# A change to a kernel

A Trainium2 kernel in Tile for eight cores. Each change is traced through the code before it is run; then its result is given, and at the end why.

## The inputs

From the reference program:

~~~python
kernel_name = 'mk_metaformer_d1_conv_nchw512_r4_e4b340'
~~~

The reference program's inputs, by name, type and shape, before any split over the cores:

~~~text
x: bfloat16 [16, 128, 32, 32]
L0_conv_Wq: bfloat16 [8, 128, 16]
L0_conv_Wk: bfloat16 [8, 128, 16]
L0_conv_Wv: bfloat16 [8, 128, 16]
L0_conv_Wproj: bfloat16 [128, 128]
L0_conv_bproj: bfloat16 [128]
L0_ffn_w_gating: bfloat16 [128, 16]
L0_ffn_w1: bfloat16 [16, 128, 512]
L0_ffn_w2: bfloat16 [16, 512, 128]
~~~

## The kernel

This version passes the check below.

~~~python
import numpy as np
import concourse.bass as bass
from concourse import mybir
F32 = mybir.dt.float32
BF = mybir.dt.bfloat16
U32 = mybir.dt.uint32
ALU = mybir.AluOpType
ACTF = mybir.ActivationFunctionType
AX = mybir.AxisListType
def input_shard_spec():
    return {"x": (("core_a", "core_b", "hbm"), None, None, None)}
def _consts():
    import ml_dtypes
    k = np.arange(128)
    ident = np.eye(128)
    upper = (k[:, None] < k[None, :]).astype(np.float32)
    ones = np.ones((128, 128))
    sel = (k[:, None] == 32 * (k[None, :] // 32) + 16).astype(np.float32)
    iota = np.tile(np.arange(256)[None, :], (128, 1))
    cb = np.concatenate([ident, upper, ones, sel, iota], axis=1).astype(ml_dtypes.bfloat16)
    ebase = np.tile(256.0 * np.arange(16)[None, :], (128, 1))
    kb = (k % 32 == 16).astype(np.float32)[:, None]
    mhalf = np.full((128, 8), -0.5)
    cf = np.concatenate([ebase, kb, mhalf], axis=1).astype(np.float32)
    return cb, cf
def kernel(tc, ins, outs):
    nc = tc.nc
    out = outs[0]
    x = ins["x"]
    cbn, cfn = _consts()
    cb_d = nc.inline_tensor(cbn, name="cbn")
    cf_d = nc.inline_tensor(cfn, name="cfn")
    from contextlib import ExitStack
    with ExitStack() as es:
        cp = es.enter_context(tc.sbuf_pool(name="const", bufs=1))
        bp = es.enter_context(tc.sbuf_pool(name="batch", bufs=2))
        pp = es.enter_context(tc.sbuf_pool(name="pexp", bufs=3))
        wp = es.enter_context(tc.sbuf_pool(name="work", bufs=2))
        dp = es.enter_context(tc.tile_pool(name="dram", bufs=1, space=bass.MemoryType.DRAM))
        psS = es.enter_context(tc.psum_pool(name="psS", bufs=2))
        psO = es.enter_context(tc.psum_pool(name="psO", bufs=2))
        psM = es.enter_context(tc.psum_pool(name="psM", bufs=2))
        X = [bp.tile([128, 1024], BF, name="X") for _ in range(2)]
        cb = cp.tile([128, 768], BF, name="cb")
        cf = cp.tile([128, 25], F32, name="cf")
        wst = cp.tile([128, 3, 8, 16], BF, name="wst")
        wqk = cp.tile([128, 2, 8, 32], BF, name="wqk")
        wpr = cp.tile([128, 2, 128], BF, name="wpr")
        wgb = cp.tile([128, 16], BF, name="wgb")
        w1 = cp.tile([128, 16, 512], BF, name="w1")
        w2 = cp.tile([128, 16, 4, 128], BF, name="w2")
        wgf = cp.tile([128, 16], F32, name="wgf")
        zrow = cp.tile([128, 128], BF, name="zrow")
        wsum = cp.tile([128, 16], F32, name="wsum")
        nc.gpsimd.memset(wqk[:], 0.0)
        nc.gpsimd.memset(wpr[:], 0.0)
        nc.gpsimd.memset(zrow[:], 0.0)
        for hh in range(2):
            nc.sync.dma_start(out=X[0][:, hh * 512:(hh + 1) * 512], in_=x[0].rearrange("c h w -> c (h w)")[:, hh * 512:(hh + 1) * 512])
        nc.scalar.dma_start(out=cb[:], in_=cb_d[:])
        for i, n in enumerate(("L0_conv_Wq", "L0_conv_Wk", "L0_conv_Wv")):
            (nc.scalar, nc.sync, nc.sync)[i].dma_start(out=wst[:, i], in_=ins[n].rearrange("h c d -> c h d"))
        nc.scalar.dma_start(out=cf[:], in_=cf_d[:])
        nc.sync.dma_start(out=X[1][:], in_=x[1].rearrange("c h w -> c (h w)"))
        nc.sync.dma_start(out=wgb[:], in_=ins["L0_ffn_w_gating"][:, :])
        for hg in range(2):
            for h in range(4):
                r = (hg * 4 + h) * 16
                nc.sync.dma_start(out=wpr[32 * h:32 * h + 16, hg, :], in_=ins["L0_conv_Wproj"][r:r + 16, :])
        nc.sync.dma_start(out=wpr[16:17, 0, :], in_=ins["L0_conv_bproj"][None, :])
        ident, upper, ones, sel, iota = (cb[:, 0:128], cb[:, 128:256], cb[:, 256:384], cb[:, 384:512], cb[:, 512:768])
        ebase, kb, mhalf = cf[:, 0:16], cf[:, 16:17], cf[:, 17:25]
        nc.gpsimd.tensor_copy(wqk[:, :, :, 0:16], wst[:, 0:2])
        nc.gpsimd.tensor_copy(wgf[:], wgb[:])
        nc.scalar.preload_act_table_set("natural_log_exp_and_others")
        def late_loads(after):
            for hh in range(2):
                d = nc.sync.dma_start(out=w1[:, hh * 8:hh * 8 + 8], in_=ins["L0_ffn_w1"][hh * 8:hh * 8 + 8].rearrange("e d h -> d e h"))
                tc.add_manual_dep(d.ins, after.ins.name, mybir.DependencyInfo(mybir.DependencyClass.Sync, mybir.DependencyReason.DATA), reason="late")
            for hh in range(2):
                d = nc.sync.dma_start(out=w2[:, hh * 8:hh * 8 + 8], in_=ins["L0_ffn_w2"][hh * 8:hh * 8 + 8].rearrange("e (p t) d -> p e t d", t=4))
                tc.add_manual_dep(d.ins, after.ins.name, mybir.DependencyInfo(mybir.DependencyClass.Sync, mybir.DependencyReason.DATA), reason="late")
        vaug = []
        for b in range(2):
            va = bp.tile([128, 8, 8, 32], BF, name="vaug")
            (nc.vector if b == 0 else nc.gpsimd).memset(va[:, :, :, 16:32], 1.0)
            vaug.append(va)
        def mtile(shape, dt, name="m"):
            return psM.tile(shape, dt, name="m")
        qT, kT, XT = [None, None], [None, None], [None, None]
        def rstd_of(mv, n, eps, name, use_act):
            ve = wp.tile([128, n], F32, name=name + "v")
            nc.vector.tensor_scalar(out=ve[:], in0=mv[:, :, 1], scalar1=eps, scalar2=None, op0=ALU.add)
            rs = wp.tile([128, n], F32, name=name + "r")
            if use_act:
                nc.scalar.activation(out=rs[:], in_=ve[:], func=ACTF.Ln)
                nc.scalar.activation(out=rs[:], in_=rs[:], func=ACTF.Exp, scale=-0.5)
            else:
                nc.gpsimd.tensor_tensor(out=rs[:], in0=ve[:], in1=mhalf[:, 0:n], op=ALU.pow)
            return rs
        def prologue(b):
            def pt(dt, name):
                t = psS.tile([128, 2, 512], F32, name="s")
                return t
            tp = mtile([128, 1024], BF)
            for j in range(8):
                nc.tensor.transpose(tp[:, j * 128:(j + 1) * 128], X[b][:, j * 128:(j + 1) * 128], ident)
            XT[b] = bp.tile([128, 8, 128], BF, name="XT")
            nc.vector.tensor_copy(XT[b][:].rearrange("p j c -> p (j c)"), tp[:])
            st = wp.tile([128, 8, 6], F32, name="st")
            mv = wp.tile([128, 8, 2], F32, name="mv")
            for j in range(8):
                nc.vector.bn_stats(out=st[:, j, :], in_=XT[b][:, j, :])
                nc.vector.bn_aggr(out=mv[:, j, :], in_=st[:, j, :])
            rs = rstd_of(mv, 8, 1e-6, "p", b == 0)
            xs = bp.tile([128, 8, 128], BF, name="xs")
            for j in range(8):
                nc.vector.tensor_scalar(out=xs[:, j, :], in0=XT[b][:, j, :], scalar1=mv[:, j, 0:1], scalar2=rs[:, j:j + 1], op0=ALU.subtract, op1=ALU.mult)
            xsf = xs[:].rearrange("p j c -> p (j c)")
            qT[b] = bp.tile([128, 2, 1024], BF, name="qT")
            kT[b] = bp.tile([128, 2, 1024], BF, name="kT")
            for hg in range(2):
                for which in range(2):
                    for c in range(2):
                        ps = mtile([128, 512], F32)
                        nc.tensor.matmul(ps[:], lhsT=wqk[:, which, hg * 4:hg * 4 + 4, :].rearrange("p h d -> p (h d)"), rhs=xsf[:, c * 512:(c + 1) * 512], start=True, stop=True)
                        if which == 0:
                            nc.vector.tensor_scalar(out=qT[b][:, hg, c * 512:(c + 1) * 512], in0=ps[:], scalar1=0.25, scalar2=None, op0=ALU.mult)
                        else:
                            nc.vector.tensor_scalar(out=kT[b][:, hg, c * 512:(c + 1) * 512], in0=ps[:], scalar1=kb, scalar2=None, op0=ALU.add)
            for jj in range(2):
                ps = mtile([128, 4, 8, 16], F32)
                for j in range(4):
                    nc.tensor.matmul(ps[:, j].rearrange("p h d -> p (h d)"), lhsT=xs[:, jj * 4 + j, :], rhs=wst[:, 2].rearrange("p h d -> p (h d)"), start=True, stop=True)
                nc.vector.tensor_copy(vaug[b][:, jj * 4:jj * 4 + 4, :, 0:16], ps[:])
        On = {}
        x1T, x1c, tn, lg, mv2, rs2 = {}, {}, {}, {}, {}, {}
        def norm_o(b, tcn, hg, ops):
            osb = wp.tile([128, 512], BF, name="osb")
            nc.vector.tensor_copy(osb[:], ops[:])
            den = mtile([128, 512], F32)
            nc.tensor.matmul(den[:], lhsT=sel, rhs=osb[:], start=True, stop=True)
            o = wp.tile([128, 512], BF, name="On%d" % hg)
            rc = wp.tile([128, 512], F32, name="rc")
            nc.vector.reciprocal(rc[:], den[:])
            nc.vector.tensor_tensor(out=o[:], in0=osb[:], in1=rc[:], op=ALU.mult)
            On[b, tcn, hg] = o
        def post(b, tcn):
            if tcn == 0:
                x1T[b] = bp.tile([128, 8, 128], F32, name="x1T")
                x1c[b] = bp.tile([128, 1024], F32, name="x1c")
                tn[b] = bp.tile([128, 8, 128], BF, name="tn")
                lg[b] = bp.tile([128, 8, 16], F32, name="lg")
                mv2[b] = bp.tile([128, 8, 2], F32, name="mv2")
                rs2[b] = bp.tile([128, 8], F32, name="rs2")
            o = [On[b, tcn, 0], On[b, tcn, 1]]
            j0 = tcn * 4
            pa = mtile([128, 512], F32)
            for hg in range(2):
                nc.tensor.matmul(pa[:], lhsT=wpr[:, hg, :], rhs=o[hg][:], start=(hg == 0), stop=(hg == 1))
            nc.vector.tensor_tensor(out=x1T[b][:, j0:j0 + 4, :].rearrange("p j c -> p (j c)"), in0=pa[:], in1=XT[b][:, j0:j0 + 4, :].rearrange("p j c -> p (j c)"), op=ALU.add)
            pb = mtile([128, 4, 128], F32)
            for j in range(4):
                for hg in range(2):
                    nc.tensor.matmul(pb[:, j, :], lhsT=o[hg][:, j * 128:(j + 1) * 128], rhs=wpr[:, hg, :], start=(hg == 0), stop=(hg == 1))
            nc.vector.tensor_tensor(out=x1c[b][:, tcn * 512:(tcn + 1) * 512], in0=pb[:].rearrange("p j c -> p (j c)"), in1=X[b][:, tcn * 512:(tcn + 1) * 512], op=ALU.add)
            st = wp.tile([128, 4, 6], F32, name="st2")
            for j in range(4):
                nc.vector.bn_stats(out=st[:, j, :], in_=x1T[b][:, j0 + j, :])
                nc.vector.bn_aggr(out=mv2[b][:, j0 + j, :], in_=st[:, j, :])
            ve = wp.tile([128, 4], F32, name="ve2")
            nc.vector.tensor_scalar(out=ve[:], in0=mv2[b][:, j0:j0 + 4, 1], scalar1=1e-5, scalar2=None, op0=ALU.add)
            nc.gpsimd.tensor_tensor(out=rs2[b][:, j0:j0 + 4], in0=ve[:], in1=mhalf[:, 0:4], op=ALU.pow)
            for j in range(j0, j0 + 4):
                nc.vector.tensor_scalar(out=tn[b][:, j, :], in0=x1T[b][:, j, :], scalar1=mv2[b][:, j, 0:1], scalar2=rs2[b][:, j:j + 1], op0=ALU.subtract, op1=ALU.mult)
            pl = mtile([128, 4, 16], F32)
            for j in range(4):
                nc.tensor.matmul(pl[:, j, :], lhsT=x1c[b][:, (j0 + j) * 128:(j0 + j + 1) * 128], rhs=wgf[:], start=True, stop=True)
            nc.vector.tensor_copy(lg[b][:, j0:j0 + 4, :], pl[:])
        def bc(ap, shape):
            return ap.unsqueeze(2).to_broadcast(shape)
        def moe(b):
            S3 = [128, 8, 16]
            v = nc.vector
            mean = mv2[b][:, :, 0]
            t0 = wp.tile(S3, F32, name="g0")
            v.tensor_tensor(out=t0[:], in0=wsum[:].unsqueeze(1).to_broadcast(S3), in1=bc(mean, S3), op=ALU.mult)
            l2 = wp.tile(S3, F32, name="g1")
            v.tensor_tensor(out=l2[:], in0=lg[b][:], in1=t0[:], op=ALU.subtract)
            m1 = wp.tile([128, 8], F32, name="m1")
            v.tensor_reduce(out=m1[:], in_=l2[:], axis=AX.X, op=ALU.max)
            d = wp.tile(S3, F32, name="gd")
            v.tensor_tensor(out=d[:], in0=l2[:], in1=bc(m1[:], S3), op=ALU.subtract)
            mk = wp.tile([128, 8, 2, 16], BF, name="mk")
            v.tensor_scalar(out=mk[:, :, 0, :], in0=d[:], scalar1=0.0, scalar2=None, op0=ALU.is_ge)
            d2 = wp.tile(S3, F32, name="gd2")
            v.scalar_tensor_tensor(out=d2[:], in0=mk[:, :, 0, :], scalar=-1e30, in1=d[:], op0=ALU.mult, op1=ALU.add)
            m2 = wp.tile([128, 8], F32, name="m2")
            v.tensor_reduce(out=m2[:], in_=d2[:], axis=AX.X, op=ALU.max)
            v.tensor_tensor(out=mk[:, :, 1, :], in0=d2[:], in1=bc(m2[:], S3), op=ALU.is_ge)
            dr = wp.tile(S3, F32, name="gdr")
            v.tensor_tensor(out=dr[:], in0=d[:], in1=bc(rs2[b][:], S3), op=ALU.mult)
            ee = wp.tile(S3, F32, name="gee")
            nc.scalar.activation(out=ee[:], in_=dr[:], func=ACTF.Exp)
            m2r = wp.tile([128, 8], F32, name="m2r")
            v.tensor_tensor(out=m2r[:], in0=m2[:], in1=rs2[b][:], op=ALU.mult)
            e2 = wp.tile([128, 8], F32, name="e2")
            nc.scalar.activation(out=e2[:], in_=m2r[:], func=ACTF.Exp)
            z = wp.tile([128, 8], F32, name="z")
            v.tensor_reduce(out=z[:], in_=ee[:], axis=AX.X, op=ALU.add)
            dn = wp.tile([128, 8], F32, name="dn")
            v.scalar_tensor_tensor(out=dn[:], in0=z[:], scalar=1e-9, in1=e2[:], op0=ALU.mult, op1=ALU.add)
            v.tensor_scalar(out=dn[:], in0=dn[:], scalar1=1.0, scalar2=None, op0=ALU.add)
            gg = wp.tile([128, 2, 8], F32, name="gg")
            v.reciprocal(gg[:, 0, :], dn[:])
            v.tensor_tensor(out=gg[:, 1, :], in0=gg[:, 0, :], in1=e2[:], op=ALU.mult)
            pos = mtile([128, 9, 32], F32)
            v8 = mk[:].rearrange("p j k e -> p j (k e)")
            nc.tensor.matmul(pos[:, 0:8, :], lhsT=upper, rhs=v8, start=True, stop=False, skip_group_check=True)
            for j in range(7):
                n = 7 - j
                nc.tensor.matmul(pos[:, j + 1:8, :], lhsT=ones, rhs=v8[:, j, :].unsqueeze(1).to_broadcast([128, n, 32]), start=False, stop=(j == 6), skip_group_check=True)
            for j in range(8):
                nc.tensor.matmul(pos[:, 8, :], lhsT=ones, rhs=v8[:, j, :], start=False, stop=(j == 7), skip_group_check=True)
            pv = wp.tile([128, 9, 2, 16], F32, name="pv")
            v.tensor_copy(pv[:].rearrange("p j k e -> p j (k e)"), pos[:])
            cnt = wp.tile([128, 16], F32, name="cnt")
            v.tensor_scalar(out=cnt[:], in0=pv[:, 8, 0, :], scalar1=256.0, scalar2=None, op0=ALU.min)
            v.tensor_tensor(out=pv[:, 0:8, 1, :], in0=pv[:, 0:8, 1, :], in1=cnt[:].unsqueeze(1).to_broadcast(S3), op=ALU.add)
            pm = wp.tile([128, 2, 8, 16], F32, name="pm")
            for k in range(2):
                v.scalar_tensor_tensor(out=pm[:, k], in0=pv[:, 0:8, k, :], scalar=1.0, in1=mk[:, :, k, :], op0=ALU.add, op1=ALU.mult)
            pc = wp.tile(S3, F32, name="pc")
            v.tensor_tensor(out=pc[:], in0=pm[:, 0], in1=pm[:, 1], op=ALU.add)
            v.tensor_scalar(out=pc[:], in0=pc[:], scalar1=-1.0, scalar2=None, op0=ALU.add)
            gt = wp.tile([128, 2, 8, 16], F32, name="gt")
            for k in range(2):
                v.tensor_tensor(out=gt[:, k], in0=mk[:, :, k, :], in1=bc(gg[:, k, :], S3), op=ALU.mult)
            gs = wp.tile(S3, F32, name="gs")
            v.tensor_tensor(out=gs[:], in0=gt[:, 0], in1=gt[:, 1], op=ALU.add)
            ixf = wp.tile([128, 2, 8], F32, name="ixf")
            for k in range(2):
                q = wp.tile(S3, F32, name="ixa")
                v.tensor_scalar(out=q[:], in0=pv[:, 0:8, k, :], scalar1=255.5, scalar2=1e6, op0=ALU.is_ge, op1=ALU.mult)
                v.tensor_tensor(out=q[:], in0=q[:], in1=pv[:, 0:8, k, :], op=ALU.add)
                v.tensor_tensor(out=q[:], in0=q[:], in1=ebase.unsqueeze(1).to_broadcast(S3), op=ALU.add)
                v.tensor_tensor(out=q[:], in0=q[:], in1=mk[:, :, k, :], op=ALU.mult)
                v.tensor_reduce(out=ixf[:, k, :], in_=q[:], axis=AX.X, op=ALU.add)
            ix = wp.tile([128, 2, 8], U32, name="ix")
            v.tensor_scalar(out=ix[:], in0=ixf[:], scalar1=4096.0, scalar2=None, op0=ALU.min)
            yield
            eo_d = dp.tile([4224, 128], BF, name="eo%d" % b)
            nc.gpsimd.dma_start(out=eo_d[4096:4224, :], in_=zrow[:])
            xg = bp.tile([128, 16, 256], BF, name="xg")
            for ep in range(8):
                C = wp.tile([128, 8, 2, 256], BF, name="C")
                for j in range(8):
                    for i in range(2):
                        e = ep * 2 + i
                        v.tensor_scalar(out=C[:, j, i, :], in0=iota, scalar1=pc[:, j, e:e + 1], scalar2=gs[:, j, e:e + 1], op0=ALU.is_equal, op1=ALU.mult)
                    if j % 2 == 1:
                        yield
                ps = mtile([128, 512], F32)
                for j in range(8):
                    nc.tensor.matmul(ps[:], lhsT=tn[b][:, j, :], rhs=C[:, j].rearrange("p i c -> p (i c)"), start=(j == 0), stop=(j == 7))
                v.tensor_copy(xg[:, 2 * ep:2 * ep + 2, :].rearrange("p i c -> p (i c)"), ps[:])
                yield
                for i in range(2):
                    e = ep * 2 + i
                    hT = wp.tile([128, 4, 256], BF, name="hT")
                    for hh in range(2):
                        ph = mtile([128, 2, 256], F32)
                        for q in range(2):
                            h = hh * 2 + q
                            nc.tensor.matmul(ph[:, q, :], lhsT=w1[:, e].rearrange("p (c t) -> p t c", t=4)[:, h, :], rhs=xg[:, e, :], start=True, stop=True)
                        v.tensor_scalar(out=hT[:, 2 * hh:2 * hh + 2, :], in0=ph[:], scalar1=0.0, scalar2=None, op0=ALU.max)
                        yield
                    po = mtile([128, 2, 128], F32)
                    for s in range(2):
                        for h in range(4):
                            nc.tensor.matmul(po[:, s, :], lhsT=hT[:, h, s * 128:(s + 1) * 128], rhs=w2[:, e, h, :], start=(h == 0), stop=(h == 3))
                    eo = wp.tile([128, 2, 128], BF, name="eo")
                    v.tensor_copy(eo[:], po[:])
                    nc.sync.dma_start(out=eo_d[e * 256:(e + 1) * 256, :].rearrange("(s p) d -> p s d", p=128), in_=eo[:])
                    yield
            G = bp.tile([128, 8, 2, 128], BF, name="G")
            for j in range(8):
                for k in range(2):
                    nc.gpsimd.indirect_dma_start(out=G[:, j, k, :], out_offset=None, in_=eo_d[:], in_offset=bass.IndirectOffsetOnAxis(ap=ix[:, k, j:j + 1], axis=0))
                yield
            fin = bp.tile([128, 1024], BF, name="fin")
            for c in range(2):
                pf = mtile([128, 4, 128], F32)
                for j in range(4):
                    for k in range(2):
                        nc.tensor.matmul(pf[:, j, :], lhsT=G[:, c * 4 + j, k, :], rhs=ident, start=(k == 0), stop=(k == 1))
                v.tensor_tensor(out=fin[:, c * 512:(c + 1) * 512], in0=pf[:].rearrange("p j c -> p (j c)"), in1=x1c[b][:, c * 512:(c + 1) * 512], op=ALU.add)
                yield
            every = cp.tile([128, 8, 1024], BF, name="every")
            with tc.collective(replica_groups=[list(range(8))], shared_outs=[every[:]], sems=1) as cc:
                (recv,) = cc.sems
                cc.remote_dma_broadcast_einops(every[:], fin[:], remote_sem=recv, repeat="R p f -> S p R f")
                cc.wait_inc(recv, 16, acquire=[every[:]])
            nc.sync.dma_start(out=out.rearrange("(r b) c h w -> b c r (h w)", b=2)[b], in_=every[:])
            yield
        prologue(0)
        ws = mtile([128, 16], F32)
        onesf = cp.tile([128, 128], F32, name="onesf")
        nc.gpsimd.memset(onesf[:], 1.0)
        nc.tensor.matmul(ws[:], lhsT=onesf[:], rhs=wgf[:], start=True, stop=True)
        nc.vector.tensor_copy(wsum[:], ws[:])
        blocks = [(b, t, hg, s, h) for b in range(2) for t in range(2) for hg in range(2) for s in range(8) for h in range(4)]
        groups = [blocks[i:i + 2] for i in range(0, len(blocks), 2)]
        P = {}
        O = {}
        def emit_S(g):
            ps = psS.tile([128, 2, 512], F32, name="s")
            for i, (b, t, hg, s, h) in enumerate(groups[g]):
                nc.tensor.matmul(ps[:, i, :], lhsT=kT[b][32 * h:32 * h + 32, hg, s * 128:(s + 1) * 128], rhs=qT[b][32 * h:32 * h + 32, hg, t * 512:(t + 1) * 512], start=True, stop=True)
            n = len(groups[g])
            p = pp.tile([128, 2, 512], BF, name="P")
            a = nc.scalar.activation(out=p[:, 0:n, :], in_=ps[:, 0:n, :], func=ACTF.Exp)
            if g == 4:
                late_loads(a)
            P[g] = p
        def emit_AV(g):
            p = P.pop(g)
            for i, (b, t, hg, s, h) in enumerate(groups[g]):
                if s == 0 and h == 0:
                    O[b, t, hg] = psO.tile([128, 512], F32, name="o")
                o = O[b, t, hg]
                nc.tensor.matmul(o[32 * h:32 * h + 32, :], lhsT=vaug[b][:, s, hg * 4 + h, :], rhs=p[:, i, :], start=(s == 0), stop=(s == 7))
                if s == 7 and h == 3:
                    norm_o(b, t, hg, O.pop((b, t, hg)))
                    if hg == 1:
                        post(b, t)
        filler = iter(())
        ng = len(groups)
        emit_S(0)
        emit_S(1)
        for g in range(ng):
            if g + 2 < ng:
                emit_S(g + 2)
            emit_AV(g)
            if g == 6:
                prologue(1)
            if g == 66:
                filler = moe(0)
            for _ in range(2):
                next(filler, None)
        for _ in filler:
            pass
        for _ in moe(1):
            pass
~~~

## The check

Each version is built for the chip and then run in the instruction-level simulator with its race detector on. The run must end, and the outputs must be finite and agree with the reference within bounds. A version can fail by a data race, a semaphore race, a deadlock, NaN or inf, wrong values, a read of memory that it has not written, or a refusal by the build. The simulator fills memory that was never written with NaN and refuses most reads of bytes that still belong to an earlier tile. Tile gives a tile its slot at its first write; tiles of one tag take their slots in the order in which the code first writes them, while other ready work may be reordered; a deadlock over slots is found when the kernel is built.

## Change 1, to the kernel above

~~~diff
--- before.py
+++ after.py
@@ -37,9 +37,9 @@
         pp = es.enter_context(tc.sbuf_pool(name="pexp", bufs=3))
         wp = es.enter_context(tc.sbuf_pool(name="work", bufs=2))
         dp = es.enter_context(tc.tile_pool(name="dram", bufs=1, space=bass.MemoryType.DRAM))
-        psS = es.enter_context(tc.psum_pool(name="psS", bufs=2))
-        psO = es.enter_context(tc.psum_pool(name="psO", bufs=2))
-        psM = es.enter_context(tc.psum_pool(name="psM", bufs=2))
+        psS = es.enter_context(tc.psum_pool(name="psS", bufs=3))
+        psO = es.enter_context(tc.psum_pool(name="psO", bufs=1))
+        psM = es.enter_context(tc.psum_pool(name="psM", bufs=1))
         X = [bp.tile([128, 1024], BF, name="X") for _ in range(2)]
         cb = cp.tile([128, 768], BF, name="cb")
         cf = cp.tile([128, 25], F32, name="cf")
@@ -50,11 +50,9 @@
         w1 = cp.tile([128, 16, 512], BF, name="w1")
         w2 = cp.tile([128, 16, 4, 128], BF, name="w2")
         wgf = cp.tile([128, 16], F32, name="wgf")
-        zrow = cp.tile([128, 128], BF, name="zrow")
         wsum = cp.tile([128, 16], F32, name="wsum")
         nc.gpsimd.memset(wqk[:], 0.0)
         nc.gpsimd.memset(wpr[:], 0.0)
-        nc.gpsimd.memset(zrow[:], 0.0)
         for hh in range(2):
             nc.sync.dma_start(out=X[0][:, hh * 512:(hh + 1) * 512], in_=x[0].rearrange("c h w -> c (h w)")[:, hh * 512:(hh + 1) * 512])
         nc.scalar.dma_start(out=cb[:], in_=cb_d[:])
@@ -85,8 +83,20 @@
             va = bp.tile([128, 8, 8, 32], BF, name="vaug")
             (nc.vector if b == 0 else nc.gpsimd).memset(va[:, :, :, 16:32], 1.0)
             vaug.append(va)
-        def mtile(shape, dt, name="m"):
-            return psM.tile(shape, dt, name="m")
+        wide = [True]
+        def mtile(shape, dt):
+            if wide[0]:
+                n = 1
+                for v in shape[1:]:
+                    n *= v
+                t = psS.tile([128, 2048 if dt == BF else 1024], dt, name="s")
+                ap = t[:, 0:n]
+                if len(shape) == 3:
+                    ap = ap.rearrange("p (a b) -> p a b", a=shape[1])
+                elif len(shape) == 4:
+                    ap = ap.rearrange("p (a b c) -> p a b c", a=shape[1], b=shape[2])
+                return ap
+            return psM.tile(shape, dt, name="m")[:]
         qT, kT, XT = [None, None], [None, None], [None, None]
         def rstd_of(mv, n, eps, name, use_act):
             ve = wp.tile([128, n], F32, name=name + "v")
@@ -99,14 +109,14 @@
                 nc.gpsimd.tensor_tensor(out=rs[:], in0=ve[:], in1=mhalf[:, 0:n], op=ALU.pow)
             return rs
         def prologue(b):
-            def pt(dt, name):
-                t = psS.tile([128, 2, 512], F32, name="s")
-                return t
             tp = mtile([128, 1024], BF)
             for j in range(8):
                 nc.tensor.transpose(tp[:, j * 128:(j + 1) * 128], X[b][:, j * 128:(j + 1) * 128], ident)
+                if j == 3:
+                    yield 1
             XT[b] = bp.tile([128, 8, 128], BF, name="XT")
             nc.vector.tensor_copy(XT[b][:].rearrange("p j c -> p (j c)"), tp[:])
+            yield
             st = wp.tile([128, 8, 6], F32, name="st")
             mv = wp.tile([128, 8, 2], F32, name="mv")
             for j in range(8):
@@ -128,16 +138,16 @@
                             nc.vector.tensor_scalar(out=qT[b][:, hg, c * 512:(c + 1) * 512], in0=ps[:], scalar1=0.25, scalar2=None, op0=ALU.mult)
                         else:
                             nc.vector.tensor_scalar(out=kT[b][:, hg, c * 512:(c + 1) * 512], in0=ps[:], scalar1=kb, scalar2=None, op0=ALU.add)
+                        yield
             for jj in range(2):
                 ps = mtile([128, 4, 8, 16], F32)
                 for j in range(4):
                     nc.tensor.matmul(ps[:, j].rearrange("p h d -> p (h d)"), lhsT=xs[:, jj * 4 + j, :], rhs=wst[:, 2].rearrange("p h d -> p (h d)"), start=True, stop=True)
                 nc.vector.tensor_copy(vaug[b][:, jj * 4:jj * 4 + 4, :, 0:16], ps[:])
+                yield
         On = {}
         x1T, x1c, tn, lg, mv2, rs2 = {}, {}, {}, {}, {}, {}
-        def norm_o(b, tcn, hg, ops):
-            osb = wp.tile([128, 512], BF, name="osb")
-            nc.vector.tensor_copy(osb[:], ops[:])
+        def norm_o(b, tcn, hg, osb):
             den = mtile([128, 512], F32)
             nc.tensor.matmul(den[:], lhsT=sel, rhs=osb[:], start=True, stop=True)
             o = wp.tile([128, 512], BF, name="On%d" % hg)
@@ -145,6 +155,7 @@
             nc.vector.reciprocal(rc[:], den[:])
             nc.vector.tensor_tensor(out=o[:], in0=osb[:], in1=rc[:], op=ALU.mult)
             On[b, tcn, hg] = o
+            yield
         def post(b, tcn):
             if tcn == 0:
                 x1T[b] = bp.tile([128, 8, 128], F32, name="x1T")
@@ -159,11 +170,15 @@
             for hg in range(2):
                 nc.tensor.matmul(pa[:], lhsT=wpr[:, hg, :], rhs=o[hg][:], start=(hg == 0), stop=(hg == 1))
             nc.vector.tensor_tensor(out=x1T[b][:, j0:j0 + 4, :].rearrange("p j c -> p (j c)"), in0=pa[:], in1=XT[b][:, j0:j0 + 4, :].rearrange("p j c -> p (j c)"), op=ALU.add)
+            yield
             pb = mtile([128, 4, 128], F32)
             for j in range(4):
                 for hg in range(2):
                     nc.tensor.matmul(pb[:, j, :], lhsT=o[hg][:, j * 128:(j + 1) * 128], rhs=wpr[:, hg, :], start=(hg == 0), stop=(hg == 1))
+                if j == 1:
+                    yield 1
             nc.vector.tensor_tensor(out=x1c[b][:, tcn * 512:(tcn + 1) * 512], in0=pb[:].rearrange("p j c -> p (j c)"), in1=X[b][:, tcn * 512:(tcn + 1) * 512], op=ALU.add)
+            yield
             st = wp.tile([128, 4, 6], F32, name="st2")
             for j in range(4):
                 nc.vector.bn_stats(out=st[:, j, :], in_=x1T[b][:, j0 + j, :])
@@ -175,8 +190,11 @@
                 nc.vector.tensor_scalar(out=tn[b][:, j, :], in0=x1T[b][:, j, :], scalar1=mv2[b][:, j, 0:1], scalar2=rs2[b][:, j:j + 1], op0=ALU.subtract, op1=ALU.mult)
             pl = mtile([128, 4, 16], F32)
             for j in range(4):
+                if j == 2:
+                    yield 1
                 nc.tensor.matmul(pl[:, j, :], lhsT=x1c[b][:, (j0 + j) * 128:(j0 + j + 1) * 128], rhs=wgf[:], start=True, stop=True)
             nc.vector.tensor_copy(lg[b][:, j0:j0 + 4, :], pl[:])
+            yield
         def bc(ap, shape):
             return ap.unsqueeze(2).to_broadcast(shape)
         def moe(b):
@@ -249,40 +267,70 @@
             ix = wp.tile([128, 2, 8], U32, name="ix")
             v.tensor_scalar(out=ix[:], in0=ixf[:], scalar1=4096.0, scalar2=None, op0=ALU.min)
             yield
-            eo_d = dp.tile([4224, 128], BF, name="eo%d" % b)
-            nc.gpsimd.dma_start(out=eo_d[4096:4224, :], in_=zrow[:])
+            eo_d = eo_ds[b]
             xg = bp.tile([128, 16, 256], BF, name="xg")
+            if b == 0:
+                xi_d = xi_ds[b]
+                scs = []
+                for k in range(2):
+                    for j in range(8):
+                        tg = wp.tile([128, 128], BF, name="tg", bufs=4)
+                        v.tensor_scalar(out=tg[:], in0=tn[b][:, j, :], scalar1=gg[:, k, j:j + 1], scalar2=None, op0=ALU.mult)
+                        d = nc.gpsimd.indirect_dma_start(out=xi_d[0:4096, :], out_offset=bass.IndirectOffsetOnAxis(ap=ix[:, k, j:j + 1], axis=0), in_=tg[:], in_offset=None, bounds_check=4095, oob_is_err=False)
+                        for q in scs:
+                            tc.declare_no_dep(d.ins, q.ins, reason="scatters write distinct rows")
+                        scs.append(d)
+                    yield
             for ep in range(8):
-                C = wp.tile([128, 8, 2, 256], BF, name="C")
-                for j in range(8):
-                    for i in range(2):
-                        e = ep * 2 + i
-                        v.tensor_scalar(out=C[:, j, i, :], in0=iota, scalar1=pc[:, j, e:e + 1], scalar2=gs[:, j, e:e + 1], op0=ALU.is_equal, op1=ALU.mult)
-                    if j % 2 == 1:
-                        yield
-                ps = mtile([128, 512], F32)
-                for j in range(8):
-                    nc.tensor.matmul(ps[:], lhsT=tn[b][:, j, :], rhs=C[:, j].rearrange("p i c -> p (i c)"), start=(j == 0), stop=(j == 7))
-                v.tensor_copy(xg[:, 2 * ep:2 * ep + 2, :].rearrange("p i c -> p (i c)"), ps[:])
-                yield
+                if b == 0:
+                    xr = wp.tile([128, 2, 2, 128], BF, name="xr", bufs=3)
+                    d = nc.sync.dma_start(out=xr[:].rearrange("p e s d -> p (e s) d"), in_=xi_d[ep * 512:(ep + 1) * 512, :].rearrange("(q p) d -> p q d", p=128))
+                    for q in scs:
+                        tc.add_manual_dep(d.ins, q.ins.name, mybir.DependencyInfo(mybir.DependencyClass.Sync, mybir.DependencyReason.DATA), reason="scattered rows")
+                    ps = mtile([128, 512], BF)
+                    for q in range(4):
+                        nc.tensor.transpose(ps[:, q * 128:(q + 1) * 128], xr[:, q // 2, q % 2, :], ident)
+                    v.tensor_copy(xg[:, 2 * ep:2 * ep + 2, :].rearrange("p i c -> p (i c)"), ps[:])
+                    yield
+                else:
+                    C = wp.tile([128, 8, 2, 256], BF, name="C")
+                    for j in range(8):
+                        for i in range(2):
+                            e = ep * 2 + i
+                            v.tensor_scalar(out=C[:, j, i, :], in0=iota, scalar1=pc[:, j, e:e + 1], scalar2=gs[:, j, e:e + 1], op0=ALU.is_equal, op1=ALU.mult)
+                    ps = mtile([128, 512], F32)
+                    for j in range(8):
+                        nc.tensor.matmul(ps[:], lhsT=tn[b][:, j, :], rhs=C[:, j].rearrange("p i c -> p (i c)"), start=(j == 0), stop=(j == 7))
+                    nc.scalar.activation(out=xg[:, 2 * ep:2 * ep + 2, :].rearrange("p i c -> p (i c)"), in_=ps[:], func=ACTF.Copy)
+                    yield
+            for ep in range(8):
+                hTs = []
                 for i in range(2):
                     e = ep * 2 + i
-                    hT = wp.tile([128, 4, 256], BF, name="hT")
+                    hT = wp.tile([128, 4, 256], BF, name="hT", bufs=4)
+                    hTs.append(hT)
                     for hh in range(2):
                         ph = mtile([128, 2, 256], F32)
                         for q in range(2):
                             h = hh * 2 + q
                             nc.tensor.matmul(ph[:, q, :], lhsT=w1[:, e].rearrange("p (c t) -> p t c", t=4)[:, h, :], rhs=xg[:, e, :], start=True, stop=True)
-                        v.tensor_scalar(out=hT[:, 2 * hh:2 * hh + 2, :], in0=ph[:], scalar1=0.0, scalar2=None, op0=ALU.max)
+                        if b == 1 and hh == 0:
+                            nc.scalar.activation(out=hT[:, 2 * hh:2 * hh + 2, :], in_=ph[:], func=ACTF.Relu)
+                        else:
+                            v.tensor_scalar(out=hT[:, 2 * hh:2 * hh + 2, :], in0=ph[:], scalar1=0.0, scalar2=None, op0=ALU.max)
                         yield
-                    po = mtile([128, 2, 128], F32)
-                    for s in range(2):
+                po = mtile([128, 4, 128], F32)
+                for i in range(2):
+                    e = ep * 2 + i
+                    for q in range(2):
                         for h in range(4):
-                            nc.tensor.matmul(po[:, s, :], lhsT=hT[:, h, s * 128:(s + 1) * 128], rhs=w2[:, e, h, :], start=(h == 0), stop=(h == 3))
-                    eo = wp.tile([128, 2, 128], BF, name="eo")
-                    v.tensor_copy(eo[:], po[:])
-                    nc.sync.dma_start(out=eo_d[e * 256:(e + 1) * 256, :].rearrange("(s p) d -> p s d", p=128), in_=eo[:])
-                    yield
+                            nc.tensor.matmul(po[:, 2 * i + q, :], lhsT=hTs[i][:, h, q * 128:(q + 1) * 128], rhs=w2[:, e, h, :], start=(h == 0), stop=(h == 3))
+                        if i == 0 or q == 0:
+                            yield 1
+                eo = wp.tile([128, 4, 128], BF, name="eo")
+                v.tensor_copy(eo[:], po[:])
+                nc.sync.dma_start(out=eo_d[ep * 512:(ep + 1) * 512, :].rearrange("(q p) d -> p q d", p=128), in_=eo[:])
+                yield
             G = bp.tile([128, 8, 2, 128], BF, name="G")
             for j in range(8):
                 for k in range(2):
@@ -303,8 +351,18 @@
                 cc.wait_inc(recv, 16, acquire=[every[:]])
             nc.sync.dma_start(out=out.rearrange("(r b) c h w -> b c r (h w)", b=2)[b], in_=every[:])
             yield
-        prologue(0)
+        for _ in prologue(0):
+            pass
         ws = mtile([128, 16], F32)
+        zbig = pp.tile([128, 16, 128], BF, name="zbig", bufs=1)
+        nc.gpsimd.memset(zbig[:], 0.0)
+        xi_ds, eo_ds = {}, {}
+        for b in range(2):
+            eo_ds[b] = dp.tile([4224, 128], BF, name="eo%d" % b)
+            nc.sync.dma_start(out=eo_ds[b][4096:4224, :], in_=zbig[:, 0, :])
+        xi_ds[0] = dp.tile([4096, 128], BF, name="xi0")
+        for q in range(2):
+            nc.sync.dma_start(out=xi_ds[0][q * 2048:(q + 1) * 2048, :].rearrange("(q p) d -> p q d", p=128), in_=zbig[:])
         onesf = cp.tile([128, 128], F32, name="onesf")
         nc.gpsimd.memset(onesf[:], 1.0)
         nc.tensor.matmul(ws[:], lhsT=onesf[:], rhs=wgf[:], start=True, stop=True)
@@ -331,24 +389,46 @@
                 o = O[b, t, hg]
                 nc.tensor.matmul(o[32 * h:32 * h + 32, :], lhsT=vaug[b][:, s, hg * 4 + h, :], rhs=p[:, i, :], start=(s == 0), stop=(s == 7))
                 if s == 7 and h == 3:
-                    norm_o(b, t, hg, O.pop((b, t, hg)))
+                    osb = wp.tile([128, 512], BF, name="osb")
+                    nc.vector.tensor_copy(osb[:], O.pop((b, t, hg))[:])
+                    front.append(norm_o(b, t, hg, osb))
                     if hg == 1:
-                        post(b, t)
-        filler = iter(())
+                        front.append(post(b, t))
+        from collections import deque
+        front, back = deque(), deque()
+        back.append(prologue(1))
+        held = [None]
+        def step():
+            for dq in ((held[0],) if held[0] else (front, back)):
+                while dq:
+                    try:
+                        held[0] = dq if next(dq[0]) else None
+                        return
+                    except StopIteration:
+                        dq.popleft()
         ng = len(groups)
-        emit_S(0)
-        emit_S(1)
-        for g in range(ng):
-            if g + 2 < ng:
-                emit_S(g + 2)
-            emit_AV(g)
-            if g == 6:
-                prologue(1)
-            if g == 66:
-                filler = moe(0)
-            for _ in range(2):
-                next(filler, None)
-        for _ in filler:
-            pass
+        wide[0] = False
+        with tc.manual_schedule(engines={mybir.EngineType.PE}):
+            emit_S(0)
+            emit_S(1)
+            emit_S(2)
+            for g in range(0, ng, 2):
+                if g > 0:
+                    emit_S(g + 2) if g + 2 < ng else None
+                if g + 3 < ng:
+                    emit_S(g + 3)
+                if g > 0:
+                    emit_AV(g - 1)
+                emit_AV(g)
+                step()
+                step()
+                if g == 66:
+                    back.append(moe(0))
+            emit_AV(ng - 1)
+        wide[0] = True
+        while front:
+            step()
         for _ in moe(1):
             pass
+        while back:
+            step()
~~~

### Trace

1. The hunks in order.
 - PSUM pools become psS 3, psO 1, psM 1.
 - `zrow` goes.
 - `mtile` now returns an AP, from psS tag "s" when `wide[0]` is set, otherwise from psM tag "m".
 - `prologue`, `norm_o` and `post` become generators; `yield 1` marks an open PSUM tile.
 - `moe(0)` builds `xg` by scattering rows into DRAM `xi0`, reloading and transposing. `moe(1)` keeps `C`.
 - The FFN uses `hT` bufs=4, a four-block `po`, and ACT Relu/Copy for b=1.
 - `zbig` zeroes `xi0` and the tail rows of both `eo` tensors.
 - The main loop goes two groups per trip, with PE under `manual_schedule` and `step()` driving the queues.

2. PSUM space. An "s" tile is 2·512·4 = 4096 B, two banks, so three take 6. psO takes 1 and psM 1, for 8 of 8. A wide BF tile is 2048·2 = 4096 B and a wide F32 tile 1024·4 = 4096 B, the same size. Every matmul output stays within one 2 KiB bank: `pos` uses 1152 B, `po` 4·128·4 = 2048 B. It fits exactly.

3. SBUF, bytes per partition, small tiles rounded to 32.
 - const: 1536+128+768+1024+512+32+16384+16384+64+64+512+16384 = 53792.
 - batch: 43616 each, including `xg` 8192 and `vaug`, `qT`, `kT`, `x1T`, `x1c`, `G` at 4096; doubled, 87232.
 - pexp: 3·2048 + 4096 = 10240.
 - work: two-slot tags sum to 23520 (`C` 8192, `eo` 1024, `rc` 2048, `On` 2048, `pv` 1152, the rest small), doubled 47040. `hT` 8192, `tg` 1024 and `xr` 3072 make 59328.
 - Total 210592. The Trainium skill's SBUF page gives about 208 KiB usable, 212992 B. About 2400 B remain: tight, but it fits.

4. Does the fixed PE order deadlock on P (3 slots) or "s" (3 slots)? First trip: S0, S1, S2, S3, AV0. S3 needs exp0 finished; exp3 needs P0 freed by AV0, and no PE instruction before AV0 needs exp3. Trip g=2: S4 needs exp1, S5 needs exp2, then AV1, AV2. In general S(g+3) needs exp(g), which needs the P slot freed by AV(g-3), issued in an earlier trip. At g=126 no S remains; AV125, AV126, then AV127. No cycle.

5. psO has one slot. The first AV of a new (b,t,hg) waits for the `osb` copy, emitted just before at `s == 7 and h == 3`. `osb` has two slots; its reader `norm_o` runs within a few steps, against 16 steps until the next `osb`. This closes.

6. psM has one slot, so an open tile must not meet another `mtile` write. The mid-tile yields (`j == 3` in prologue, `j == 1` and `j == 2` in post, the `po` ones) all yield 1, and `held[0] = dq if next(dq[0]) else None` returns the next step to the same generator. Bare yields come after the evacuating instruction.

7. Timing of producers. Prologue(1) has 2+8+2 = 12 yields and finishes by about g=12; S(64), the first with b=1, is emitted at g=62. AV(63) comes at g=64; norm_o and post(0,1) take six steps through g=68. `moe(0)` is appended at g=66 but runs at g=70, after `lg` is complete, because `front` goes first.

8. The scatter. `ix` is e·256+pos, or 4096 when dropped; `bounds_check=4095, oob_is_err=False` skips 4096. Kept rows differ across tokens and experts, so the 16 scatters write distinct rows. Does `declare_no_dep` lose the ordering after the zero fill? The first scatter overlaps both fills and waits for them; later scatters issue from the same gpsimd engine after that wait. Each `xr` load carries a Sync dependency on all of `scs`. Unfilled rows hold zeros from `zbig`, so nothing unwritten is read.

9. Values. `tg` is tn·gate, matching the one-hot product with `gs`. Row ep·512+q·128+p transposes into `xg` expert 2ep+q//2, column (q%2)·128+p. The transpose's output is BF like its input, as the skill's PSUM page requires. `eo` row ep·512+(2i+q)·128+p is expert 2ep+i, slot q·128+p. Row 4096 is zero via `zbig[:, 0, :]`.

10. Accumulation flags. `po` runs its four groups to completion one after another, so each start clears bits only of finished blocks. `pos` starts with one start=True and accumulates afterwards, unchanged.

11. End of loop. From g=70 to 126 there are 58 steps; front work for b=1 takes 1+6+1 = 8, leaving 50 for `moe(0)`: 1+2+8, then 39 of 8 per pair. It stops held in pair 4 with `po` open. `while front` first finishes that pair, then norm_o and post(1,1); the step that empties `front` falls into `back` and writes half of pair 5's first `hT`. Then all of `moe(1)` is emitted.

12. Does that half-written `hT` deadlock? It holds one of four slots until pair 5's `po`, whose second `hT` is first written after all sixteen of `moe(1)`. With slots drawn from a free pool, three remain; `moe(1)` needs two at a time, and its own `po` frees them. Had only two slots existed, one pair could not have been held. Other tiles of `moe(0)` still live (`xg`, `ix`, `x1c`) have two slots for two users. `every` is filled by moe(1) first, then moe(0), in the same order on all cores.

13. Engines. Relu and Copy are in every table set; ACT and VectorE read PSUM legally, and gpsimd touches none. Outside the manual region psS tiles follow in code order.

14. Weighing. No fault is established. The riskiest new access is the unordered scatters into `xi0`, closed by distinct `ix` rows and the `scs` dependencies on the loads; next are the 2400 B SBUF margin and the `hT` slot held over `moe(1)`. The forecast is a pass.

Verdict before the run: it passes the check (chance of passing: 73 in 100).

### Result

The version passed the check.

## Why change 1 passed

A near version deadlocked:

~~~text
concourse.bass_interp.DeadlockException: Deadlock detected!
Tile m_1314 (needed by I-1315, InstMatmult from kernel.py::314) is waiting for a slot of tag 'm' (without tag= or offset=, a tile's tag is its name) of pool 'psM' (bufs=1); all of that tag's slots are held by m_1304.
If the tiles on a line above must be live at the same time, raise bufs= for their tag or give some of them another tag.
Core 0, ins I-1316, InstMatmult from kernel.py::314 deadlocked waiting for instruction I-1315, InstMatmult from kernel.py::314 to start in instruction I-1316
[cut]
~~~

From that version to this one (the hunks that bear on the fault; 3 others are left out):

~~~diff
--- before.py
+++ after.py
@@ -305,7 +305,9 @@
                     yield
             for ep in range(8):
+                hTs = []
                 for i in range(2):
                     e = ep * 2 + i
-                    hT = wp.tile([128, 4, 256], BF, name="hT")
+                    hT = wp.tile([128, 4, 256], BF, name="hT", bufs=4)
+                    hTs.append(hT)
                     for hh in range(2):
                         ph = mtile([128, 2, 256], F32)
@@ -318,14 +320,16 @@
                             v.tensor_scalar(out=hT[:, 2 * hh:2 * hh + 2, :], in0=ph[:], scalar1=0.0, scalar2=None, op0=ALU.max)
                         yield
-                    if i == 0:
-                        po = mtile([128, 4, 128], F32)
+                po = mtile([128, 4, 128], F32)
+                for i in range(2):
+                    e = ep * 2 + i
                     for q in range(2):
                         for h in range(4):
-                            nc.tensor.matmul(po[:, 2 * i + q, :], lhsT=hT[:, h, q * 128:(q + 1) * 128], rhs=w2[:, e, h, :], start=(h == 0), stop=(h == 3))
-                    if i == 1:
-                        eo = wp.tile([128, 4, 128], BF, name="eo")
-                        v.tensor_copy(eo[:], po[:])
-                        nc.sync.dma_start(out=eo_d[ep * 512:(ep + 1) * 512, :].rearrange("(q p) d -> p q d", p=128), in_=eo[:])
-                    yield
+                            nc.tensor.matmul(po[:, 2 * i + q, :], lhsT=hTs[i][:, h, q * 128:(q + 1) * 128], rhs=w2[:, e, h, :], start=(h == 0), stop=(h == 3))
+                        if i == 0 or q == 0:
+                            yield 1
+                eo = wp.tile([128, 4, 128], BF, name="eo")
+                v.tensor_copy(eo[:], po[:])
+                nc.sync.dma_start(out=eo_d[ep * 512:(ep + 1) * 512, :].rearrange("(q p) d -> p q d", p=128), in_=eo[:])
+                yield
             G = bp.tile([128, 8, 2, 128], BF, name="G")
             for j in range(8):
@@ -394,9 +398,10 @@
         front, back = deque(), deque()
         back.append(prologue(1))
+        held = [None]
         def step():
-            for dq in (front, back):
+            for dq in ((held[0],) if held[0] else (front, back)):
                 while dq:
                     try:
-                        next(dq[0])
+                        held[0] = dq if next(dq[0]) else None
                         return
                     except StopIteration:
~~~

The place most likely to break is `psM`, cut to one slot while PE runs in written order. The rule comes from the message and the code: a tile of tag 'm' must be evacuated before any later 'm' tile is first written on that fixed queue.

The near version opened `po` under `if i == 0:`, wrote two of its four blocks (eight of its sixteen matmuls), then went on to `i == 1`, whose `ph = mtile([128, 2, 256], F32)` needs the same slot. `po` could be released only by `v.tensor_copy(eo[:], po[:])`, which needs matmuls queued behind that `ph` matmul. The message says `m_1314`, needed by I-1315, waits on `m_1304`. By the hunk headers, line 314 of the near version is the `ph` matmul, four lines above the `v.tensor_scalar` on line 318. The ids fit `po` as `m_1304`: eight matmuls, one `hT`, then `ph`.

This version computes both `hTs` first, opens `po` afterwards, and evacuates it with no `ph` in between. Its mid-tile pauses are `yield 1`, and `held[0] = dq if next(dq[0]) else None` sends the next step back to the same generator, so `front` work cannot open an 'm' tile meanwhile. Keeping two `hT` live per pair is covered by `bufs=4`.

On a chip. No chip run of this version is shown, and a pass in the simulator leaves that open.

The trace in hindsight. The forecast was right. Step 6 decided it, naming the one-slot rule and the `held[0]` line; step 12 added the `hT` slots. Recounted: 53792 + 87232 + 10240 + 59328 = 210592 B; 29 trips give 58 steps, less 8 leaves 50, less 11 leaves 39 = 4·8 + 7, so the loop stops with the pair of index 4 held. Step 12 rested on a guess, "with slots drawn from a free pool"; the pass shows that this order of `hT` writes does not deadlock. It also settles the 2400 B SBUF margin, and the simulator reported no race on the scatters. Step 6 left unsaid that `ph` and `po` of one generator can block each other without any interleaving.

To carry over. When a PSUM tag is cut to one slot and PE order is fixed by hand, list every first write of that tag between a tile's first write and its evacuation, both inside the same generator and across each yield where another generator may run.
